# A change to a kernel

A Trainium2 kernel in raw Bass. Each change is traced through the code before it is run; then its result is given, and at the end why.

## The inputs

From the reference program:

~~~python
kernel_name = 'mk_decoder_postln_d1_seqx_r4_2c579a'
~~~

The reference program's inputs, by name, type and shape:

~~~text
x: float32 [8, 512, 256]
ctx_1024: float32 [8, 1024, 256]
L0_attn_Wq: float32 [1024, 256]
L0_attn_Wk: float32 [1024, 256]
L0_attn_Wv: float32 [256, 256]
L0_attn_Wdl: float32 [192, 256]
L0_attn_Wdt: float32 [16, 256]
L0_attn_Wout: float32 [256, 256]
L0_attn_A_log: float32 [16]
L0_attn_dt_bias: float32 [16]
L0_attn_Lp: float32 [16, 12]
L0_attn_ln_g: float32 [256]
L0_attn_ln_b: float32 [256]
L0_xattn_Wq: float32 [256, 256]
L0_xattn_Wk: float32 [256, 256]
L0_xattn_Wv: float32 [256, 256]
L0_xattn_Wo: float32 [256, 256]
L0_xattn_bo: float32 [256]
L0_ffn_gate_w: float32 [32, 256]
L0_ffn_gate_b: float32 [32]
L0_ffn_w1: float32 [32, 257, 1024]
L0_ffn_w2: float32 [32, 1025, 256]
~~~

## The kernel

This version passes the check below. Parts that the changes do not touch are left out, as marked.

~~~python
from contextlib import ExitStack
import numpy as np
import concourse.bass as bass
from concourse import mybir
F32 = mybir.dt.float32
BF16 = mybir.dt.bfloat16
ALU = mybir.AluOpType
ACT = mybir.ActivationFunctionType
AX_X = mybir.AxisListType.X
P = 128
B, T, D = 8, 512, 256
H, S, HD = 16, 64, 16
LV, LEVELS = 12, 10
KV = 1024
E, F = 32, 1024
G = T // P
KD = D // P
PAIRS = H // 2
BLK = 32
BANK = 512
EG = 4
GROUPS = E // EG
FC = F // P
WCOLS = EG * KD * F
assert WCOLS == EG * FC * D
EPS = 1e-5
HL = H * LEVELS
BH = B * H
# ... lines 29 to 36 left out
NCONST = 15
# ... lines 38 to 49 left out
class Shared:
    pass
def negated_abs(nc, out, x):
    return nc.vector.scalar_tensor_tensor(out=out, in0=x, scalar=-1.0, in1=x, op0=ALU.mult, op1=ALU.min)
def log1p_poly(eng, acc, u):
    c = _log1p_coefficients()
    eng.tensor_scalar(acc, u, c[0], None, ALU.mult)
    eng.drain()
    for ck in c[1:]:
        eng.scalar_tensor_tensor(out=acc, in0=acc, scalar=ck, in1=u, op0=ALU.add, op1=ALU.mult)
        eng.drain()
def layer_norm_stats(nc, dve, src, stats, mv):
    for g in range(G):
        nc.vector.bn_stats(stats[:, g, :], src[:, g, :])
    dve.drain()
# ... lines 65 to 70 stand in the diff
        self.index = {s: jobs(names) for s, names in lists.items()}
        sizes = [len(lists[s]) for s in SECTIONS]
        n = dict(zip(SECTIONS, sizes))
        self.per_batch = n["mid"]
        assert self.per_batch % slots == 0
        self.start = {"pro": 0, "first": n["pro"], "mid": n["pro"] + n["first"]}
        self.start["last"] = self.start["mid"] + (B - 2) * n["mid"]
        self.start["tail"] = self.start["last"] + n["last"]
        self.slots = slots
    def slot(self, sec, name):
        return (self.start[sec] + self.index[sec][name]) % self.slots
    def count(self, sec, b, name):
        return self.latest(sec, b, (name, 0))
# ... lines 84 to 90 left out
def sections(eng, body, unrolled=False):
# ... lines 92 to 101 left out
def flags(sec):
    return sec not in ("pro", "tail"), sec in ("mid", "last", "tail"), sec in ("first", "mid")
def sa_pair(sec, i, lag):
# ... lines 105 to 110 stand in the diff
    if section == "pro":
        return ["dl", ("v", 0)], v
    for i in range(PAIRS if now else 4):
        a += [("state", i)] * (sa_pair(section, i, 2) is not None)
        a += [("qk", i)] * now
# ... lines 116 to 121 stand in the diff
    return a, v
ACT_SLOTS, DVE_SLOTS = 2, 2
SA_ACT = Lane({s: sa_jobs(s)[0] for s in SECTIONS}, ACT_SLOTS)
# ... lines 125 to 133 left out
def self_attention(nc, sh, dram):
    with ExitStack() as ctx:
        def sb(name, shape, dt=F32):
# ... lines 137 to 172 stand in the diff
        psV = ctx.enter_context(nc.psum_tensor("psV", [P, DVE_SLOTS, 2 * BANK], F32))
        halves = lambda t: [t[:].rearrange("p a b -> p (a b)")[:, n * T:(n + 1) * T] for n in range(2)]
# ... lines 175 to 178 left out
        dt_loaded, level_loaded, v_loaded = sem("sa_dt_loaded"), sem("sa_level_loaded"), sem("sa_v_loaded")
        qk_loaded, w_loaded, tokens_loaded = sem("sa_qk_loaded"), sem("sa_w_loaded"), sem("sa_tokens_loaded")
        xt_loaded = [sem(f"sa_xt_loaded_{b}") for b in range(B)]
        zeroed, wdt_zeroed, ident_ones, ident_ready = (
            sem("sa_zeroed"), sem("sa_wdt_zeroed"), sem("sa_ident_ones"), sem("sa_ident_ready"))
# ... lines 184 to 187 left out
        act_full, act_evac = sem("sa_act_full"), sem("sa_act_evac")
        dve_full, dve_evac = sem("sa_dve_full"), sem("sa_dve_evac")
        z_ready, expz, poly_ready, lam_used, z_used = (
            sem("sa_z_ready"), sem("sa_expz"), sem("sa_poly_ready"), sem("sa_lam_used"), sem("sa_z_used"))
# ... lines 192 to 197 left out
        rows = lambda name: dram[name].rearrange("(k p) n -> p k n", p=P)
        @block.sync
        def _(sp):
# ... lines 201 to 210 left out
            sp.dma_start(alog[:], dram["A_log"]).then_inc(dt_loaded, 16)
            for b in range(2, B, 2):
                load_x(b)
            sp.dma_start(wv[:], rows("WvT")).then_inc(v_loaded, 16)
            for b in range(1, B, 2):
                load_x(b)
            for dst, src in ((wq, "WqT"), (wk, "WkT")):
                sp.dma_start(dst[:], rows(src)).then_inc(qk_loaded, 16)
            sp.dma_start(wo[:], rows("WoutT")).then_inc(w_loaded, 16)
            for dst, src in ((lng, "ln_g"), (lnb, "ln_b")):
                sp.dma_start(dst[:], dram[src].broadcast_to([P, D])).then_inc(w_loaded, 16)
# ... lines 222 to 227 stand in the diff
                now, prev, nxt = flags(sec)
                def before(i, name):
                    return (name, i - 1) if i else ("before", name, PAIRS - 1)
                def take_a(name, after=None):
                    pe.wait_ge(act_evac, SA_ACT.latest(sec, b, (name, 0), (after, ACT_SLOTS)))
                    return psA[:, SA_ACT.slot(sec, name)]
# ... lines 234 to 236 left out
                def evacuated_a(name):
                    pe.wait_ge(act_evac, SA_ACT.latest(sec, b, (name, ACT_SLOTS)))
                def project_levels(bn):
                    out = take_a("dl")
                    for g in range(G):
                        at = g // 2 * BANK + g % 2 * HL
# ... lines 243 to 338 left out
                def transpose_distances():
                    for n in range(4):
# ... lines 341 to 343 left out
                        for g in range(G):
# ... lines 345 to 350 stand in the diff
                    project_levels(0)
# ... lines 352 to 356 left out
                    pe.wait_ge(zeroed, 3)
                    pe.wait_ge(qk_loaded, 16 * 2)
                    return
                for i in range(PAIRS if now else 4):
# ... lines 361 to 400 left out
                    if i == 7 and sec == "first":
                        pe.wait_ge(w_loaded, 16 * 3)
                    if i == 3 and prev:
                        for r in range(2):
# ... lines 405 to 407 left out
                            for g in range(2):
                                for k in range(KD):
                                    t0 = (2 * r + g) * P
# ... lines 411 to 416 stand in the diff
        def _(act):
            def body(sec, b):
                now, prev, nxt = flags(sec)
                bn = b + 1 if now else 0
                def full(name):
                    act.wait_ge(act_full, SA_ACT.count(sec, b, name))
                    return psA[:, SA_ACT.slot(sec, name)]
# ... lines 424 to 442 left out
                def normalise(r):
                    act.wait_ge(rstd_ready, b * 2 + (r - 1))
                    for g in range(G):
                        dst = n1[:, g, :] if r == 0 else sh.x[:, bass.ds((b - 1) * G, G), :][:, g, :]
# ... lines 447 to 449 left out
                def token_decays():
# ... lines 451 to 453 left out
                    for n in range(4):
                        act.wait_ge(dist_transposed, n + 1)
# ... lines 456 to 461 stand in the diff
                    nc.scalar.activation(alog[:], alog[:], ACT.Exp).then_inc(rate_ready, 1)
# ... lines 463 to 467 left out
                    act.wait_ge(zeroed, 3)
                    return
                for i in range(PAIRS):
# ... lines 471 to 486 left out
                    if i == 1 and sec == "first":
# ... lines 488 to 490 left out
                        nc.scalar.activation(diff[:], diff[:], ACT.Exp, scale=-1.0).then_inc(decay_ready, 1)
# ... lines 492 to 499 left out
                    if i == 5 and nxt:
# ... lines 501 to 506 stand in the diff
        @block.gpsimd
        def _(pool):
            nc.gpsimd.memset(wdt[:], 0.0).then_inc(wdt_zeroed, 1)
# ... lines 510 to 526 left out
            def body(sec, b):
# ... lines 528 to 618 left out
                for i in range(PAIRS):
# ... lines 620 to 625 left out
                    if i == 7 and sec == "first":
                        pool.wait_ge(w_loaded, 16 * 3)
# ... lines 628 to 635 left out
                    if i == 5 and prev:
# ... lines 637 to 642 stand in the diff
            hg = lambda t: t.rearrange("p (h g) -> p h g", g=G)
            lamv = lam[:].rearrange("p g h l -> p h g l")
            def body(sec, b):
                now, prev, nxt = flags(sec)
                bn = b + 1 if now else 0
                def full(name):
                    dve.wait_ge(dve_full, SA_DVE.count(sec, b, name))
                    return psV[:, SA_DVE.slot(sec, name)]
# ... lines 651 to 711 left out
                def decay_sums():
# ... lines 713 to 722 left out
                    nc.vector.tensor_scalar(dt_g, dt_g, alog[:, 0:1], -1.0, ALU.mult, ALU.mult)
                    dve.drain()
# ... lines 725 to 730 stand in the diff
                    dve.wait_ge(dt_loaded, 16 * 3)
# ... lines 732 to 736 left out
                    dve.wait_ge(zeroed, 3)
# ... lines 738 to 742 left out
                for i in range(PAIRS):
# ... lines 744 to 788 left out
                    if i == 5 and nxt:
# ... lines 790 to 809 stand in the diff
    for j in range(EG):
        e = bass.ds(e0 + j, 1)
        if which == 1:
            src = dram["w1"][e, 0:D, :].rearrange("o (p k) n -> p (o k n)", k=KD)
# ... lines 814 to 837 stand in the diff
        return a, v
    now, prev, nxt = section != "tail", section != "first", section in ("first", "mid")
# ... lines 840 to 861 left out
CA_ACT = Lane({s: ca_jobs(s)[0] for s in SECTIONS}, 2)
# ... lines 863 to 865 left out
def cross_attention(nc, sh, dram):
    with ExitStack() as ctx:
        def sb(name, shape, dt=F32):
# ... lines 869 to 883 stand in the diff
        mx = sb("mx", [P, 2, 16, 2])
        nm, nr = sb("nm", [P, 16]), sb("nr", [P, 16])
        NM = sb("NM", [P, 8, 16], BF16)
# ... lines 887 to 893 left out
        P8p, mgp = sb("P8", [P, T]), sb("mg", [P, D])
        P8, mg = P8p[0:E], mgp[0:E]
        m8, nm8, sume, rsum = sb("m8", [E, 8]), sb("nm8", [E, 1]), sb("sume", [E, 1]), sb("rsum", [E, 1])
        P8T = sb("P8T", [P, G, E])
# ... lines 898 to 961 stand in the diff
                             nmT[:]).then_inc(nm_stacked, 16)
# ... lines 963 to 975 stand in the diff
                    else:
                        for q in range(QUADS):
                            sp.wait_ge(stacked[q], (b + 1) * STACKED)
                        load_group_weights(sp, sh, dram, 1, 0, 0)
# ... lines 980 to 986 stand in the diff
                    sp.wait_ge(p8_ready, b)
# ... lines 988 to 1000 stand in the diff
                        load_group_weights(sp, sh, dram, 1, 1, EG)
                        sp.wait_ge(av_done, B * STEPS)
                        load_group_weights(sp, sh, dram, 2, 1, EG)
            sections(sp, body)
            sp.wait_ge(p8_saved, 16 * (B + 1))
        @block.tensor
        def _(pe):
            def body(sec, b):
                now, prev, nxt = flags(sec)
                def take_a(name, after=None):
                    pe.wait_ge(act_evac, CA_ACT.latest(sec, b, (name, 0), (after, 2)))
                    return psA[:, CA_ACT.slot(sec, name)]
# ... lines 1013 to 1015 left out
                def evacuated_a(name):
                    pe.wait_ge(act_evac, CA_ACT.count(sec, b, name) + 2)
                def transpose_x(name, src):
                    out = take_a(name)
                    for k in range(KD):
                        for g in range(G):
                            last = nc.tensor.transpose(out[:, k * T + g * P:k * T + (g + 1) * P],
                                                       src[:, g, k * P:(k + 1) * P], sh.ident[:])
                    last.then_inc(act_full, 1)
                def project_k(hk):
                    out = take_a(("k", hk))
                    for n in range(2):
                        for k in range(KD):
                            last = nc.tensor.matmul(out[:, n * BANK:(n + 1) * BANK], wk[:, k, hk * P:(hk + 1) * P],
                                                    cT[:, k, n * BANK:(n + 1) * BANK], start=(k == 0), stop=(k == KD - 1))
                    last.then_inc(act_full, 1)
                def project_q():
                    out = take_a("q", after="x1T")
                    for hk in range(2):
                        for k in range(KD):
                            last = nc.tensor.matmul(out[:, hk * T:(hk + 1) * T], wq[:, k, hk * P:(hk + 1) * P], x1T[:, k, :],
                                                    start=(k == 0), stop=(k == KD - 1))
                    last.then_inc(act_full, 1)
                def project_v(hv):
                    out = take_a(("v", hv))
                    for c in range(KT):
                        for k in range(KD):
                            last = nc.tensor.matmul(out[:, c * P:(c + 1) * P], cT[:, k, c * P:(c + 1) * P],
                                                    wv[:, k, hv * P:(hv + 1) * P], start=(k == 0), stop=(k == KD - 1))
                    last.then_inc(act_full, 1)
                def max_scores(pos, *ks):
# ... lines 1047 to 1049 left out
                    for k in ks:
                        out = take_v(max_step(pos)[0][k])
                        hh = 4 * (q % 2) + pos % KT // 2
                        g, half = 2 * (pos % 2) + k // 2, k % 2
# ... lines 1054 to 1056 left out
                def max_transpose(pos):
                    for name in max_step(pos)[1]:
                        done = (pos // KT - 1)
                        pe.wait_ge(nm_ready, b * QUADS + done + 1)
                        out = take_v(name)
# ... lines 1062 to 1078 stand in the diff
                        return CA_ACT.count("pro", 0, ("v", 0)) + 2
                    if sec == "last":
# ... lines 1081 to 1083 left out
                def o_transposes(bb, q):
                    out = take_v(("otr", q))
                    pe.wait_ge(acc_evac, bb * QUADS + q + 2)
                    for g in range(G):
# ... lines 1088 to 1117 stand in the diff
                    maxima = now and (nxt or s + LEAD < STEPS)
                    if maxima:
# ... lines 1120 to 1192 left out
        def _(act):
            act.nop().then_inc(act_evac, 2)
            act.nop().then_inc(acc_evac, 1)
            act.nop().then_inc(x2_copied, 1)
            def body(sec, b):
                now, prev, nxt = flags(sec)
                def full(name):
                    act.wait_ge(act_full, CA_ACT.count(sec, b, name))
                    return psA[:, CA_ACT.slot(sec, name)]
                def to_rows(name, dst):
# ... lines 1203 to 1212 stand in the diff
                    evac_whole(hk, ("k", hk))
                def evac_q():
                    evac_whole(2, "q")
                def evac_v(hv):
# ... lines 1217 to 1227 stand in the diff
                    if now:
                        for pp in range(2):
                            src = full(("s", s, pp))
                            if pp == 0 and (s >= 2 or prev):
                                act.wait_ge(av_done, per_batch(sec, b, STEPS, s - 1))
                            nc.scalar.activation(Pr[:, (2 * s + pp) % 4, :], src, ACT.Exp, scale=CA_SCALE
                                                 ).then_inc(act_evac, 1)
# ... lines 1235 to 1259 left out
                    if s % KT == 0 and ((now and s) or (prev and s == 0)):
                        bb, q = (b, s // KT - 1) if s else (b - 1, 3)
                        act.wait_ge(av_done, (bb * QUADS + q + 1) * KT)
                        nc.scalar.copy(OT[:], acc[:]).then_inc(acc_evac, 1)
# ... lines 1264 to 1278 stand in the diff
                last.then_inc(bo_added, 1)
# ... lines 1280 to 1287 stand in the diff
                        last = nc.gpsimd.tensor_tensor(xs[:, g], xb(b + 1)[:, g], zero[:].broadcast_to([P, D]), ALU.add)
                    last.then_inc(xs_ready, 1)
                    pool.drain()
# ... lines 1291 to 1312 stand in the diff
                    dve.wait_ge(dve_full, CA_DVE.count(sec, b, name))
                    return psV[:, CA_DVE.slot(sec, name)]
# ... lines 1315 to 1340 left out
                def outputs(q):
# ... lines 1342 to 1345 left out
                    for g in range(G):
                        last = nc.vector.tensor_tensor(ov[:, g, 4 * q:4 * q + 4], src[:, g, :, 0:HD],
                                                       rec[:, g].unsqueeze(2).broadcast_to([P, 4, HD]), ALU.mult)
# ... lines 1349 to 1358 stand in the diff
                    return
# ... lines 1360 to 1370 left out
                                nc.vector.tensor_tensor(o2[:, g, :], full(("wo", g))[:, 0:D], xb(b - 1)[:, g, :], ALU.add
                                                        ).then_inc(dve_evac, 1)
# ... lines 1373 to 1418 left out
        def sb(name, shape, dt=F32):
            return ctx.enter_context(nc.sbuf_tensor(name, shape, dt))
        def sem(name):
            return ctx.enter_context(nc.semaphore(name))
        w1 = [t[:].rearrange("p (e k f) -> p e k f", e=EG, k=KD) for t in sh.w1]
        w2 = [t[:].rearrange("p (e c d) -> p e c d", e=EG, c=FC) for t in sh.w2]
# ... lines 1425 to 1441 left out
        b1_full, b1_ready, zeroed, mg_ready = sem("ex_b1"), sem("ex_b1_ready"), sem("ex_zeroed"), sem("ex_mg")
# ... lines 1443 to 1445 left out
        full, summed, var, rstd_ready, y_ready, saved = (
            sem("co_full"), sem("co_summed"), sem("co_var"), sem("co_rstd"), sem("co_y"), sem("co_saved"))
# ... lines 1448 to 1635 left out
def decoder_layer(nc, dram, out):
    sh = Shared()
    with ExitStack() as ctx:
        sh.x = ctx.enter_context(nc.sbuf_tensor("x_tok", [P, B * G, D], F32))
        sh.ident = ctx.enter_context(nc.sbuf_tensor("ident", [P, P], F32))
        sh.identb = ctx.enter_context(nc.sbuf_tensor("identb", [P, P], BF16))
        sh.mhalf = ctx.enter_context(nc.sbuf_tensor("mhalf", [P, 8], F32))
# ... lines 1643 to 1658 stand in the diff
    return np.ascontiguousarray(w.reshape(D, QUADS, 4, HD).transpose(0, 1, 3, 2)).reshape(D, D)
def kernel(**inputs):
# ... lines 1661 to 1665 left out
    arrays = {
# ... lines 1667 to 1672 left out
        "dt_bias": np.ascontiguousarray(np.tile(a["L0_attn_dt_bias"], B)[:, None]),
# ... lines 1674 to 1680 left out
    dram = {n: nc.dram_tensor("in_" + n, v.shape, mybir.dt.from_np(v.dtype), kind="ExternalInput").ap()
            for n, v in arrays.items()}
# ... lines 1683 to 1686 left out
~~~

## The check

Each version is built for the chip and then run in the instruction-level simulator with its race detector on. The run must end, and the outputs must be finite and agree with the reference within bounds. A version can fail by a data race, a semaphore race, a deadlock, NaN or inf, wrong values, a read of memory that it has not written, or a refusal by the build. The simulator fills memory that was never written with NaN and refuses most reads of bytes that still belong to an earlier tile.

## Change 1, to the kernel above

~~~diff
--- before.py
+++ after.py
@@ -65,6 +65,79 @@
     for g in range(G):
         last = nc.vector.bn_aggr(mv[:, g, :], stats[:, g, :])
     return last
+class Region:
+    def __init__(self, tensor):
+        self.tensor, self.at = tensor, 0
+    def take(self, *shape, dt=F32):
+        n = int(np.prod(shape)) * (2 if dt == BF16 else 4) // 4
+        ap = self.tensor[:, self.at:self.at + n]
+        self.at += n
+        assert self.at <= WCOLS
+        names = [f"n{k}" for k in range(len(shape))]
+        sizes = {n: v for n, v in zip(names[1:], shape[1:])}
+        ap = ap.bitcast(BF16) if dt == BF16 else ap
+        return ap if len(shape) == 1 else ap.rearrange(f"p ({' '.join(names)}) -> p {' '.join(names)}", **sizes)
+QUADS, KT = 4, KV // P
+STEPS = QUADS * KT
+LEAD = 12
+TAIL_STEPS = 30
+CA_SCALE = HD ** -0.5
+ROWS = 6 * HD
+Q_PARTS = (0, 0, 0, 1, 1, 2)
+K_PARTS = (0, 1, 2, 0, 1, 0)
+STACKED = 16 * 2 * len(Q_PARTS)
+OUTPUTS, X1T, PROJECT_V1, PROJECT_Q, MERGE, PROJECT_O, NORM = 1, 0, 1, 4, 2, 4, 7
+PROJECT_K, X2T, COPY_X2, GATE, GATE_EXP, TOP8, TOP8_T, PICK, PICK_T = (7, 12), 9, 10, 12, 14, 20, 21, 28, 29
+PROJECT_V0 = 20
+def cross_buffers(nc, sh, ctx):
+    def sem(name):
+        return ctx.enter_context(nc.semaphore(name))
+    c = sh.ca = Shared()
+    early, half, scores, values = Region(sh.w1[0]), Region(sh.w2[0]), Region(sh.w1[1]), Region(sh.w2[1])
+    c.QP, c.R = early.take(2, 3, T, dt=BF16), early.take(KV)
+    c.cT, c.wq, c.KP = early.take(KD, KV), early.take(KD, D), early.take(2, 3, KV, dt=BF16)
+    c.Kst, c.Qst = zip(*((r.take(8, KV, dt=BF16), r.take(8, T, dt=BF16)) for r in (half, scores)))
+    c.x1T, c.xs = half.take(KD, T), half.take(G, D)
+    c.wk, c.wv = scores.take(KD, D), scores.take(KD, D)
+    c.Vc = values.take(KT, H, BLK)
+    c.Pr = values.take(4, 2 * T)
+    c.zero = ctx.enter_context(nc.sbuf_tensor("zero", [P, 1], F32))
+    c.qk_loaded, c.ctx_loaded, c.wv_loaded = sem("ca_wqk"), sem("ca_ctx"), sem("ca_wv")
+    c.whole_ready, c.parts_ready = sem("ca_whole_ready"), sem("ca_parts_ready")
+    c.stacked = [sem(f"ca_stacked_{q}") for q in range(QUADS)]
+    c.vc_zeroed, c.kst_filled = sem("ca_vc_zeroed"), sem("ca_kst_filled")
+def parts(c, eng, ops, n, count, pieces=1):
+    eng.wait_ge(c.whole_ready, count)
+    def cut(t, m):
+        w = KV // pieces
+        if n < 2:
+            return t[:, m * w:(m + 1) * w]
+        return t if pieces == 1 else t[:, m * w // T, m * w % T:m * w % T + w]
+    if n < 2:
+        high, mid, low, r = c.KP[:, n, 0, :], c.KP[:, n, 1, :], c.KP[:, n, 2, :], c.R[:]
+    else:
+        high, mid, low = c.QP[:, :, 0, :], c.QP[:, :, 1, :], c.QP[:, :, 2, :]
+        r = c.R[:].rearrange("p (h t) -> p h t", h=2)
+    zeros = c.zero[:].broadcast_to([P, KV // pieces])
+    if n == 2 and pieces == 1:
+        zeros = c.zero[:].unsqueeze(2).broadcast_to([P, 2, T])
+    for m in range(pieces):
+        ops.tensor_tensor(cut(high, m), cut(r, m), zeros, ALU.add)
+    eng.drain()
+    for m in range(pieces):
+        ops.tensor_tensor(cut(r, m), cut(r, m), cut(high, m), ALU.subtract)
+    eng.drain()
+    for m in range(pieces):
+        ops.tensor_tensor(cut(mid, m), cut(r, m), zeros, ALU.add)
+    eng.drain()
+    for m in range(pieces):
+        ops.tensor_tensor(cut(low, m), cut(r, m), cut(mid, m), ALU.subtract)
+    eng.drain().then_inc(c.parts_ready, 1)
+def stack(c, sp, q):
+    hk, heads, rows = q // 2, slice(4 * (q % 2), 4 * (q % 2) + 4), slice(64 * (q % 2), 64 * (q % 2) + 64)
+    for r in range(6):
+        sp.dma_start(c.Kst[hk][r:ROWS:6, heads], c.KP[rows, hk, K_PARTS[r], :]).then_inc(c.stacked[q], 16)
+        sp.dma_start(c.Qst[hk][r:ROWS:6, heads], c.QP[rows, hk, Q_PARTS[r], :]).then_inc(c.stacked[q], 16)
 SECTIONS = ("pro", "first", "mid", "last", "tail")
 class Lane:
     def __init__(self, lists, slots):
@@ -105,6 +178,7 @@
     now, prev, _ = flags(sec)
     p = i - lag
     return (p if now else None) if p >= 0 else (p + PAIRS if prev else None)
+CROSS_JOBS = {0: ["x1T"], 1: ["cq"], 3: [("ck", 0), ("ck", 1)]}
 def sa_jobs(section):
     now, prev, nxt = flags(section)
     a, v = [], []
@@ -116,6 +190,7 @@
         a += ["yT"] * (i == 2 and prev)
         a += [("ktok", i)] * (sa_pair(section, i, 1) is not None)
         a += ["dl"] * (i == 0 and nxt) + [("v", 1)] * (i == 2 and now) + [("v", 0)] * (i == 5 and nxt)
+        a += CROSS_JOBS.get(i, []) if section == "tail" else []
         v += [("score", i)] * (sa_pair(section, i, 1) is not None)
         v += [("far", i)] * (sa_pair(section, i, 2) is not None)
         v += [("out", 0), ("out", 1)] * (i == 3 and prev)
@@ -137,36 +212,33 @@
             return ctx.enter_context(nc.sbuf_tensor(name, shape, dt))
         def sem(name):
             return ctx.enter_context(nc.semaphore(name))
-        wq, wk = sb("wq", [P, KD, H * S]), sb("wk", [P, KD, H * S])
-        wv, wdl, wo = sb("wv", [P, KD, D]), sb("wdl", [P, KD, HL]), sb("wo", [P, KD, D])
+        ca = sh.ca
+        XT = Region(sh.w1[0]).take(B, KD, T)
+        first, second, third = Region(sh.w1[1]), Region(sh.w2[0]), Region(sh.w2[1])
+        QK, LF, NEAR = first.take(4, 2 * T), first.take(H, G, BLK), first.take(H, G, BLK)
+        wq, wk = second.take(KD, H * S), second.take(KD, H * S)
+        EB, EA, BL = second.take(H * G, 16), second.take(H * G, 8), second.take(5, H * G)
+        second.at = 6144
+        diff = second.take(H, G, BLK)
+        zl, ul, lam, DL = third.take(G, H, LEVELS), third.take(G * HL), third.take(G, H, LEVELS), third.take(G, HL)
+        wv, wdl, wdt, cgb = third.take(KD, D), third.take(KD, HL), third.take(KD, 3 * H), third.take(H, G)
+        sh.cgT = third.take(G, BH)
+        third.at = 4096
+        Y, YT, o, n1 = third.take(G, H * HD), third.take(KD, T), third.take(G, D), third.take(G, D)
+        wo = sb("wo", [P, KD, D])
         lp = sb("lp", [P, HL])
         lng, lnb = sb("lng", [P, D]), sb("lnb", [P, D])
-        XT = sb("XT", [P, B, KD, T])
-        wdt, dtb, alog = sb("wdt", [P, KD, 3 * H]), sb("dtb", [P, 1]), sb("alog", [P, 1])
-        DL = sb("DL", [P, G, HL])
+        dtb, alog = sb("dtb", [P, 1]), sb("alog", [P, 1])
         V = sb("V", [P, G, D])
-        zl = sb("zl", [P, G, H, LEVELS])
-        ul = sb("ul", [P, G * HL])
-        lam = sb("lam", [P, G, H, LEVELS])
         LC = sb("LC", [P, ZERO + 1])
         VPF = sb("VPF", [P, G, 5, H])
         VP = sb("VP", [P, 2, G, 5, 2 * HD])
         upper = sb("upper", [P, G, H, 4])
         CF = sb("CF", [P, G, 4, H])
-        diff = sb("diff", [P, H, G, BLK])
-        cgb = sb("cgb", [P, H, G])
-        EA, EB = sb("EA", [P, H * G, 8]), sb("EB", [P, H * G, 16])
-        BL = sb("BL", [P, 5, H * G])
-        LF = sb("LF", [P, H, G, BLK])
-        NEAR = sb("NEAR", [P, H, G, BLK])
-        QK = sb("QK", [P, 4, 2 * T])
         Kt = sb("Kt", [P, T])
         Mst = sb("Mst", [P, SLOTS, HD])
         WT = sb("WT", [P, 2, 2, G, BLK])
         tmp = sb("tmp", [P, G, 4, 2 * HD])
-        Y = sb("Y", [P, G, H * HD])
-        YT = sb("YT", [P, KD, T])
-        o, n1 = sb("o", [P, G, D]), sb("n1", [P, G, D])
         stats, mv = sb("stats", [P, G, 6]), sb("mv", [P, G, 2])
         rstd, shift = sb("rstd", [P, G, 1]), sb("shift", [P, G, 1])
         psA = ctx.enter_context(nc.psum_tensor("psA", [P, ACT_SLOTS, 2 * BANK], F32))
@@ -222,6 +294,15 @@
             for b in range(B):
                 sp.dma_start(sh.x[:, G * b:G * (b + 1), :], dram["x"][b].rearrange("(g p) d -> p g d", p=P)
                              ).then_inc(tokens_loaded, 16)
+            sp.wait_ge(act_full, SA_ACT.count("last", B - 1, ("qk", 0)))
+            sp.dma_start(ca.wq[:], rows("cWqT")).then_inc(ca.qk_loaded, 16)
+            sp.dma_start(ca.cT[:], dram["ctxT"][:, 0:KV].rearrange("(k p) t -> p k t", p=P)).then_inc(ca.ctx_loaded, 16)
+            sp.wait_ge(act_full, SA_ACT.count("last", B - 1, ("qk", PAIRS - 1)))
+            sp.dma_start(ca.wk[:], rows("cWkT")).then_inc(ca.qk_loaded, 16)
+            sp.dma_start(ca.wv[:], rows("cWvT")).then_inc(ca.wv_loaded, 16)
+            sp.wait_ge(ca.parts_ready, 2)
+            stack(ca, sp, 0)
+            stack(ca, sp, 1)
         @block.tensor
         def _(pe):
             def body(sec, b):
@@ -345,6 +426,29 @@
                             last = nc.tensor.transpose(bank(BANKS_DIST[n])[:, g * P:(g + 1) * P],
                                                        dist[:, n, g * P:(g + 1) * P], sh.ident[:])
                         last.then_inc(dist_transposed, 1)
+                def cross_tokens():
+                    out = take_a("x1T")
+                    for k in range(KD):
+                        for g in range(G):
+                            last = nc.tensor.transpose(out[:, k * T + g * P:k * T + (g + 1) * P],
+                                                       sh.x[:, g, k * P:(k + 1) * P], sh.ident[:])
+                    last.then_inc(act_full, 1)
+                def cross_queries():
+                    pe.wait_ge(ca.qk_loaded, 16 * 2)
+                    out = take_a("cq")
+                    evacuated_a("x1T")
+                    for hk in range(2):
+                        for k in range(KD):
+                            last = nc.tensor.matmul(out[:, hk * T:(hk + 1) * T], ca.wq[:, k, hk * P:(hk + 1) * P],
+                                                    ca.x1T[:, k, :], start=(k == 0), stop=(k == KD - 1))
+                    last.then_inc(act_full, 1)
+                def cross_keys(hk):
+                    out = take_a(("ck", hk))
+                    for n in range(2):
+                        for k in range(KD):
+                            last = nc.tensor.matmul(out[:, n * BANK:(n + 1) * BANK], ca.wk[:, k, hk * P:(hk + 1) * P],
+                                                    ca.cT[:, k, n * BANK:(n + 1) * BANK], start=(k == 0), stop=(k == KD - 1))
+                    last.then_inc(act_full, 1)
                 if sec == "pro":
                     pe.wait_ge(level_loaded, 16 * 3)
                     pe.wait_ge(xt_loaded[0], 16)
@@ -411,6 +515,15 @@
                                     last = nc.tensor.matmul(out[:, g * D:(g + 1) * D], YT[:, k, t0:t0 + P], wo[:, k, :],
                                                             start=(k == 0), stop=(k == KD - 1))
                             last.then_inc(dve_full, 1)
+                    if sec == "tail":
+                        if i == 0:
+                            cross_tokens()
+                        if i == 1:
+                            cross_queries()
+                        if i == 3:
+                            pe.wait_ge(ca.ctx_loaded, 16)
+                            cross_keys(0)
+                            cross_keys(1)
             sections(pe, body, unrolled=True)
             pe.drain()
         @block.scalar
@@ -456,6 +569,12 @@
                         last = nc.scalar.copy(sh.dec[:, :, n, :], bank(BANKS_DIST[n]).rearrange("p (g c) -> p g c", g=G))
                     last.then_inc(dec_ready, 1)
                     act.drain().then_inc(dve_evac, DVE_SLOTS)
+                def cross_whole(name, count):
+                    src = full(name)
+                    if count:
+                        act.wait_ge(ca.parts_ready, count)
+                    nc.scalar.copy(ca.R[:], src).then_inc(act_evac, 1)
+                    act.drain().then_inc(ca.whole_ready, 1)
                 if sec == "pro":
                     act.nop().then_inc(act_evac, ACT_SLOTS)
                     act.wait_ge(dt_loaded, 16 * 3)
@@ -501,6 +620,14 @@
                         distances()
                     if i == 6 and nxt:
                         decays()
+                    if sec == "tail" and i == 0:
+                        nc.scalar.copy(ca.x1T[:].rearrange("p k t -> p (k t)"), full("x1T")).then_inc(act_evac, 1)
+                    if sec == "tail" and i == 1:
+                        cross_whole("cq", 0)
+                    if sec == "tail" and i == 4:
+                        cross_whole(("ck", 0), 1)
+                    if sec == "tail" and i == 6:
+                        cross_whole(("ck", 1), 2)
                     if i == 7 and prev:
                         normalise(1)
             sections(act, body)
@@ -637,6 +764,15 @@
                         scale_by_lng()
                     if i == 7 and prev:
                         layer_norm_factors(1)
+                    if i == 1 and sec == "tail":
+                        pool.wait_ge(lam_used, B)
+                        pool.wait_ge(act_full, SA_ACT.count("last", B - 1, ("qk", PAIRS - 1)))
+                        nc.gpsimd.memset(ca.Vc[:], 0.0)
+                        pool.drain()
+                        nc.gpsimd.memset(ca.Vc[:, :, :, HD:HD + 1], 1.0).then_inc(ca.vc_zeroed, 1)
+                        pool.drain()
+                        nc.gpsimd.memset(ca.Kst[0][ROWS:ROWS + 32], -1.0).then_inc(ca.kst_filled, 1)
+                        pool.drain()
             sections(pool, body)
         @block.vector
         def _(dve):
@@ -725,6 +861,7 @@
                     nc.vector.tensor_tensor_scan(out=cg, data0=ones, data1=dt_g, initial=0.0, op0=ALU.mult, op1=ALU.add
                                                  ).then_inc(cg_ready, 1)
                 if sec == "pro":
+                    nc.vector.memset(ca.zero[:], 0.0)
                     dve.wait_ge(level_loaded, 16 * 3)
                     dve.wait_ge(expz, 1)
                     log1p_poly(nc.vector, lam[:].rearrange("p g h l -> p (g h l)"), ul[:])
@@ -790,20 +927,12 @@
                         level_factors()
                     if i == 7 and nxt:
                         block_factors()
+                    if sec == "tail" and i == 1:
+                        parts(ca, dve, nc.vector, 2, 1)
+                    if sec == "tail" and i == 4:
+                        parts(ca, dve, nc.vector, 0, 2)
             sections(dve, body)
             dve.drain()
-class Region:
-    def __init__(self, tensor):
-        self.tensor, self.at = tensor, 0
-    def take(self, *shape, dt=F32):
-        n = int(np.prod(shape)) * (2 if dt == BF16 else 4) // 4
-        ap = self.tensor[:, self.at:self.at + n]
-        self.at += n
-        assert self.at <= WCOLS
-        names = [f"n{k}" for k in range(len(shape))]
-        sizes = {n: v for n, v in zip(names[1:], shape[1:])}
-        ap = ap.bitcast(BF16) if dt == BF16 else ap
-        return ap if len(shape) == 1 else ap.rearrange(f"p ({' '.join(names)}) -> p {' '.join(names)}", **sizes)
 def load_group_weights(sp, sh, dram, which, n, e0):
     dst = sh.w1[n][:] if which == 1 else sh.w2[n][:]
     dst = dst.rearrange("p (e c) -> p e c", e=EG)
@@ -814,24 +943,12 @@
         else:
             src = dram["w2"][e, 0:F, :].rearrange("o (p c) n -> p (o c n)", c=FC)
         sp.dma_start(dst[:, j, :], src).then_inc((sh.w1_loaded if which == 1 else sh.w2_loaded)[n], 16)
-QUADS, KT = 4, KV // P
-STEPS = QUADS * KT
-LEAD = 12
-TAIL_STEPS = 30
-CA_SCALE = HD ** -0.5
-ROWS = 6 * HD
-Q_PARTS = (0, 0, 0, 1, 1, 2)
-K_PARTS = (0, 1, 2, 0, 1, 0)
-STACKED = 16 * 2 * len(Q_PARTS)
-OUTPUTS, X1T, PROJECT_V1, PROJECT_Q, MERGE, PROJECT_O, NORM = 1, 0, 1, 4, 2, 4, 7
-PROJECT_K, X2T, COPY_X2, GATE, GATE_EXP, TOP8, TOP8_T, PICK, PICK_T = (7, 12), 9, 10, 12, 14, 20, 21, 28, 29
-PROJECT_V0 = 20
 def max_step(pos):
     return [("m", pos, k) for k in range(4)], ([("nmT", pos // KT - 1)] if pos % KT == 0 and pos else [])
 def ca_jobs(section):
     a, v = [], []
     if section == "pro":
-        a = ["x1T", "q", ("k", 0), ("k", 1), ("v", 0)]
+        a = [("v", 0)]
         for pos in range(LEAD):
             m, n = max_step(pos)
             v += m + n
@@ -869,15 +986,10 @@
             return ctx.enter_context(nc.sbuf_tensor(name, shape, dt))
         def sem(name):
             return ctx.enter_context(nc.semaphore(name))
-        early, half, scores, values = Region(sh.w1[0]), Region(sh.w2[0]), Region(sh.w1[1]), Region(sh.w2[1])
-        KP, QP = early.take(2, 3, KV, dt=BF16), early.take(2, 3, T, dt=BF16)
-        R, cT, wq = early.take(KV), early.take(KD, KV), early.take(KD, D)
-        Kst, Qst = zip(*((r.take(8, KV, dt=BF16), r.take(8, T, dt=BF16)) for r in (half, scores)))
-        x1T, xs = half.take(KD, T), half.take(G, D)
-        wk, wv = scores.take(KD, D), scores.take(KD, D)
-        Vc = values.take(KT, H, BLK)
-        Pr = values.take(4, 2 * T)
-        wo, zero = sb("cwo", [P, KD, D]), sb("zero", [P, 1])
+        ca = sh.ca
+        KP, QP, R, cT, wq, Kst, Qst, x1T, xs, wk, wv, Vc, Pr, zero = (
+            ca.KP, ca.QP, ca.R, ca.cT, ca.wq, ca.Kst, ca.Qst, ca.x1T, ca.xs, ca.wk, ca.wv, ca.Vc, ca.Pr, ca.zero)
+        wo = sb("cwo", [P, KD, D])
         gw = sb("gw", [P, KD, E])
         gb, bo = sb("gb", [E, 1]), sb("bo", [P, D])
         x2T, oT = sb("x2T", [P, KD, T]), sb("oT", [P, KD, T])
@@ -898,64 +1010,30 @@
         psA = ctx.enter_context(nc.psum_tensor("cpsA", [P, 2, 2 * BANK], F32))
         psV = ctx.enter_context(nc.psum_tensor("cpsV", [P, 3, BANK], F32))
         acc = ctx.enter_context(nc.psum_tensor("cacc", [P, BANK], F32))
-        qk_loaded, w_loaded, ctx_loaded, zeroed = sem("ca_wqk"), sem("ca_w"), sem("ca_ctx"), sem("ca_zeroed")
+        ctx_loaded, whole_ready, parts_ready, stacked = ca.ctx_loaded, ca.whole_ready, ca.parts_ready, ca.stacked
+        w_loaded, zeroed = sem("ca_w"), sem("ca_zeroed")
         act_full, act_evac = sem("ca_act_full"), sem("ca_act_evac")
         dve_full, dve_evac = sem("ca_dve_full"), sem("ca_dve_evac")
-        whole_ready, parts_ready = sem("ca_whole_ready"), sem("ca_parts_ready")
-        stacked = [sem(f"ca_stacked_{q}") for q in range(QUADS)]
         nm_ready, nmt_ready, nm_stacked = sem("ca_nm_ready"), sem("ca_nmt_ready"), sem("ca_nm_stacked")
         av_done, acc_evac, o_ready = sem("ca_av_done"), sem("ca_acc_evac"), sem("ca_o_ready")
         var, rstd_ready = sem("ca_var"), sem("ca_rstd")
         bo_added, x2_ready, x2_copied, xs_ready = sem("ca_bo_added"), sem("ca_x2"), sem("ca_x2_copied"), sem("ca_xs")
         l_ready, e_ready, p8_ready, p8_saved = sem("ca_l"), sem("ca_e"), sem("ca_p8"), sem("ca_p8_saved")
         block = ctx.enter_context(nc.Block())
-        def parts(eng, ops, n, count, pieces=1):
-            eng.wait_ge(whole_ready, count)
-            def cut(t, c):
-                w = KV // pieces
-                if n < 2:
-                    return t[:, c * w:(c + 1) * w]
-                return t if pieces == 1 else t[:, c * w // T, c * w % T:c * w % T + w]
-            if n < 2:
-                high, mid, low, r = KP[:, n, 0, :], KP[:, n, 1, :], KP[:, n, 2, :], R[:]
-            else:
-                high, mid, low = QP[:, :, 0, :], QP[:, :, 1, :], QP[:, :, 2, :]
-                r = R[:].rearrange("p (h t) -> p h t", h=2)
-            zeros = zero[:].broadcast_to([P, KV // pieces])
-            if n == 2 and pieces == 1:
-                zeros = zero[:].unsqueeze(2).broadcast_to([P, 2, T])
-            for c in range(pieces):
-                ops.tensor_tensor(cut(high, c), cut(r, c), zeros, ALU.add)
-            eng.drain()
-            for c in range(pieces):
-                ops.tensor_tensor(cut(r, c), cut(r, c), cut(high, c), ALU.subtract)
-            eng.drain()
-            for c in range(pieces):
-                ops.tensor_tensor(cut(mid, c), cut(r, c), zeros, ALU.add)
-            eng.drain()
-            for c in range(pieces):
-                ops.tensor_tensor(cut(low, c), cut(r, c), cut(mid, c), ALU.subtract)
-            eng.drain().then_inc(parts_ready, 1)
         ctx_b = lambda b: dram["ctxT"][:, bass.ds(b * KV, KV)].rearrange("(k p) t -> p k t", p=P)
         xb = lambda b: sh.x[:, bass.ds(b * G, G), :]
         @block.sync
         def _(sp):
-            for dst, src in ((wq, "cWqT"), (wk, "cWkT")):
-                sp.dma_start(dst[:], dram[src].rearrange("(k p) n -> p k n", p=P)).then_inc(qk_loaded, 16)
-            sp.dma_start(cT[:], ctx_b(0)).then_inc(ctx_loaded, 16)
-            for dst, src in ((wv, "cWvT"), (wo, "cWoT"), (gw, "gateT")):
+            for dst, src in ((wo, "cWoT"), (gw, "gateT")):
                 sp.dma_start(dst[:], dram[src].rearrange("(k p) n -> p k n", p=P)).then_inc(w_loaded, 16)
             sp.dma_start(bo[:], dram["bo"].broadcast_to([P, D])).then_inc(w_loaded, 16)
             sp.dma_start(gb[:], dram["gate_b"]).then_inc(w_loaded, 16)
-            def stack(b, q, free=None):
-                hk, heads, rows = q // 2, slice(4 * (q % 2), 4 * (q % 2) + 4), slice(64 * (q % 2), 64 * (q % 2) + 64)
+            def stack_later(b, q, free):
                 if free is not None:
                     sp.wait_ge(act_full, free)
                 if q == 0:
                     sp.wait_ge(parts_ready, b * 3 + 2)
-                for r in range(6):
-                    sp.dma_start(Kst[hk][r:ROWS:6, heads], KP[rows, hk, K_PARTS[r], :]).then_inc(stacked[q], 16)
-                    sp.dma_start(Qst[hk][r:ROWS:6, heads], QP[rows, hk, Q_PARTS[r], :]).then_inc(stacked[q], 16)
+                stack(ca, sp, q)
             def stack_max(b, q):
                 sp.wait_ge(nmt_ready, b * QUADS + q + 1)
                 sp.dma_start(Qst[q // 2][ROWS:ROWS + 3, 4 * (q % 2):4 * (q % 2) + 4, :].rearrange("p h t -> p (h t)"),
@@ -963,13 +1041,11 @@
             def body(sec, b):
                 now, prev, nxt = flags(sec)
                 if sec == "pro":
-                    stack(0, 0)
                     sp.wait_ge(parts_ready, 3)
-                    stack(0, 1)
+                    stack(ca, sp, 2)
                     stack_max(0, 0)
-                    stack(0, 2)
                 if now:
-                    stack(b, 3, free=CA_ACT.count(sec, b, ("s", 0, 1)) if prev else None)
+                    stack_later(b, 3, free=CA_ACT.count(sec, b, ("s", 0, 1)) if prev else None)
                     sp.wait_ge(act_full, CA_ACT.count(sec, b, ("v", 1)))
                     if nxt:
                         sp.dma_start(cT[:], ctx_b(b + 1)).then_inc(ctx_loaded, 16)
@@ -980,7 +1056,7 @@
                     stack_max(b, 1)
                     stack_max(b, 2)
                     if nxt:
-                        stack(b + 1, 0, free=CA_ACT.count(sec, b, ("s", 8, 1)))
+                        stack_later(b + 1, 0, free=CA_ACT.count(sec, b, ("s", 8, 1)))
                 if nxt:
                     sp.wait_ge(parts_ready, b * 3 + 6)
                 if prev:
@@ -988,13 +1064,13 @@
                     sp.dma_start(sh.p8_dram[:, bass.ds((b - 1) * T, T)], P8).then_inc(p8_saved, 16)
                 if now:
                     if nxt:
-                        stack(b + 1, 1, free=CA_ACT.count(sec, b, ("s", 16, 1)))
+                        stack_later(b + 1, 1, free=CA_ACT.count(sec, b, ("s", 16, 1)))
                     else:
                         sp.wait_ge(act_full, CA_ACT.count(sec, b, ("s", 16, 1)))
                         load_group_weights(sp, sh, dram, 2, 0, 0)
                     stack_max(b, 3)
                     if nxt:
-                        stack(b + 1, 2, free=CA_ACT.count(sec, b, ("s", 24, 1)))
+                        stack_later(b + 1, 2, free=CA_ACT.count(sec, b, ("s", 24, 1)))
                         stack_max(b + 1, 0)
                     else:
                         sp.wait_ge(act_full, CA_ACT.count(sec, b, ("s", STEPS - 1, 1)))
@@ -1062,17 +1138,17 @@
                         nc.tensor.transpose(out[:, 0:P // 2].bitcast(BF16), NM[:].rearrange("p a b -> p (a b)"),
                                             sh.identb[:]).then_inc(dve_full, 1)
                 def values(bb, s):
-                    q, c = s // KT, s % KT
-                    if c == 0:
+                    q, chunk = s // KT, s % KT
+                    if chunk == 0:
                         pe.wait_ge(acc_evac, bb * QUADS + q + 1)
                         if q == 0:
                             pe.wait_ge(act_evac, v0_evacuated(bb))
                         if q == 2:
                             evacuated_a(("v", 1))
                     for jj in range(4):
-                        last = nc.tensor.matmul(acc[BLK * jj:BLK * (jj + 1), :], Vc[:, c, 4 * q + jj, :],
+                        last = nc.tensor.matmul(acc[BLK * jj:BLK * (jj + 1), :], Vc[:, chunk, 4 * q + jj, :],
                                                 Pr[:, (2 * s + jj // 2) % 4, (jj % 2) * T:(jj % 2 + 1) * T],
-                                                start=(c == 0), stop=(c == KT - 1))
+                                                start=(chunk == 0), stop=(chunk == KT - 1))
                     last.then_inc(av_done, 1)
                 def v0_evacuated(bb):
                     if sec == "first":
@@ -1088,30 +1164,26 @@
                         last = nc.tensor.transpose(out[:, g * P:(g + 1) * P], OT[:, g * P:(g + 1) * P], sh.ident[:])
                     last.then_inc(dve_full, 1)
                 if sec == "pro":
-                    transpose_x("x1T", sh.x[:, 0:G, :])
-                    pe.wait_ge(qk_loaded, 16 * 2)
-                    project_q()
-                    pe.wait_ge(ctx_loaded, 16)
-                    project_k(0)
-                    project_k(1)
-                    pe.wait_ge(w_loaded, 16 * 5)
-                    project_v(0)
-                    pe.wait_ge(zeroed, 4)
                     for pos in range(LEAD):
                         max_scores(pos, 0, 1, 2, 3)
                         max_transpose(pos)
+                        if pos == 1:
+                            pe.wait_ge(ca.wv_loaded, 16)
+                            project_v(0)
+                    pe.wait_ge(w_loaded, 16 * 4)
+                    pe.wait_ge(ca.kst_filled, 2)
                     return
                 for s in range(STEPS if now else TAIL_STEPS):
-                    q, c = s // KT, s % KT
+                    q, chunk = s // KT, s % KT
                     if now:
-                        if c == 0:
+                        if chunk == 0:
                             pe.wait_ge(nm_stacked, (b * QUADS + q + 1) * 16)
                         def score_pair(pp):
                             out = take_a(("s", s, pp))
                             for n in range(2):
                                 hh = 4 * (q % 2) + 2 * pp + n
                                 last = nc.tensor.matmul(out[:, n * T:(n + 1) * T],
-                                                        Kst[q // 2][0:ROWS + 3, hh, c * P:(c + 1) * P],
+                                                        Kst[q // 2][0:ROWS + 3, hh, chunk * P:(chunk + 1) * P],
                                                         Qst[q // 2][0:ROWS + 3, hh, :], start=True, stop=True)
                             last.then_inc(act_full, 1)
                         score_pair(0)
@@ -1203,10 +1275,7 @@
                     nc.scalar.copy(dst[:].rearrange("p k t -> p (k t)"), full(name)).then_inc(act_evac, 1)
                 def evac_whole(n, name):
                     src = full(name)
-                    if sec != "pro":
-                        act.wait_ge(parts_ready, (b + 1) * 3 + (n + 1) % 3)
-                    elif n < 2:
-                        act.wait_ge(parts_ready, n + 1)
+                    act.wait_ge(parts_ready, (b + 1) * 3 + (n + 1) % 3)
                     nc.scalar.copy(R[:], src).then_inc(act_evac, 1)
                     act.drain().then_inc(whole_ready, 1)
                 def evac_k(hk):
@@ -1217,11 +1286,7 @@
                     src = full(("v", hv)).rearrange("p (c h d) -> p c h d", c=KT, d=HD)
                     nc.scalar.copy(Vc[:, :, 8 * hv:8 * hv + 8, 0:HD], src).then_inc(act_evac, 1)
                 if sec == "pro":
-                    to_rows("x1T", x1T)
-                    evac_q()
-                    evac_k(0)
-                    evac_k(1)
-                    act.wait_ge(zeroed, 4)
+                    act.wait_ge(ca.vc_zeroed, 1)
                     evac_v(0)
                     return
                 for s in range(STEPS if now else TAIL_STEPS):
@@ -1264,15 +1329,12 @@
             sections(act, body)
         @block.gpsimd
         def _(pool):
-            for t in (Vc, NM, P8p, mgp):
-                nc.gpsimd.memset(t[:], 0.0)
+            for t in (NM, P8p, mgp):
+                last = nc.gpsimd.memset(t[:], 0.0)
+            last.then_inc(zeroed, 1)
+            parts(ca, pool, nc.gpsimd, 1, 3, pieces=4)
+            nc.gpsimd.memset(Kst[1][ROWS:ROWS + 32], -1.0).then_inc(ca.kst_filled, 1)
             pool.drain()
-            nc.gpsimd.memset(Vc[:, :, :, HD:HD + 1], 1.0).then_inc(zeroed, 1)
-            pool.drain()
-            for k in Kst:
-                nc.gpsimd.memset(k[ROWS:ROWS + 32], -1.0).then_inc(zeroed, 1)
-            pool.drain()
-            pool.wait_ge(zeroed, 4)
             def add_bo(b):
                 for g in range(G):
                     last = nc.gpsimd.tensor_tensor(xb(b)[:, g], xb(b)[:, g], bo[:], ALU.add)
@@ -1280,8 +1342,7 @@
             def body(sec, b):
                 now, prev, nxt = flags(sec)
                 if sec == "pro":
-                    pool.wait_ge(w_loaded, 16 * 5)
-                    pool.wait_ge(act_full, CA_ACT.count("pro", 0, "x1T"))
+                    pool.wait_ge(w_loaded, 16 * 4)
                     add_bo(0)
                 if nxt:
                     for g in range(G):
@@ -1291,22 +1352,20 @@
                     add_bo(b + 1)
                     for q in range(QUADS):
                         pool.wait_ge(stacked[q], b * STACKED + STACKED)
-                    parts(pool, nc.gpsimd, 2, b * 3 + 4, pieces=4)
+                    parts(ca, pool, nc.gpsimd, 2, b * 3 + 4, pieces=4)
                 if prev:
                     pool.wait_ge(var, b)
                     nc.gpsimd.tensor_tensor(rstd[:, :, 0], mv[:, :, 1], sh.eps[:, 0:G], ALU.add)
                     pool.drain()
                     nc.gpsimd.tensor_tensor(rstd[:, :, 0], rstd[:, :, 0], sh.mhalf[:, 0:G], ALU.pow).then_inc(rstd_ready, 1)
                 if nxt:
-                    parts(pool, nc.gpsimd, 0, b * 3 + 5, pieces=4)
-                    parts(pool, nc.gpsimd, 1, b * 3 + 6, pieces=4)
+                    parts(ca, pool, nc.gpsimd, 0, b * 3 + 5, pieces=4)
+                    parts(ca, pool, nc.gpsimd, 1, b * 3 + 6, pieces=4)
             sections(pool, body)
         @block.vector
         def _(dve):
             dve.nop().then_inc(dve_evac, 3)
             dve.nop().then_inc(p8_saved, 16)
-            nc.vector.memset(zero[:], 0.0)
-            dve.drain().then_inc(zeroed, 1)
             def body(sec, b):
                 now, prev, nxt = flags(sec)
                 def full(name):
@@ -1349,10 +1408,8 @@
                     dve.drain().then_inc(o_ready, 1)
                     dve.nop().then_inc(dve_evac, 1)
                 if sec == "pro":
-                    for count, n in enumerate((2, 0, 1)):
-                        parts(dve, nc.vector, n, count + 1)
-                    dve.wait_ge(w_loaded, 16 * 5)
-                    dve.wait_ge(zeroed, 4)
+                    dve.wait_ge(zeroed, 1)
+                    dve.wait_ge(w_loaded, 16 * 4)
                     for pos in range(LEAD):
                         max_jobs(pos, 0, 1, 2, 3)
                         max_rows(pos)
@@ -1643,16 +1700,16 @@
         sh.eps = ctx.enter_context(nc.sbuf_tensor("eps", [P, 8], F32))
         sh.mT = ctx.enter_context(nc.sbuf_tensor("mT", [P, KD, E, B], F32))
         sh.p8_dram = nc.dram_tensor("p8_scratch", (E, B * T), F32, kind="Internal").ap()
-        with ExitStack() as attn:
-            sh.dec = attn.enter_context(nc.sbuf_tensor("dec", [P, G, 4, BH], F32))
-            sh.cgT = attn.enter_context(nc.sbuf_tensor("cgT", [P, G, BH], F32))
-            sh.tconst = attn.enter_context(nc.sbuf_tensor("tconst", [P, NCONST], F32))
-            self_attention(nc, sh, dram)
         with ExitStack() as weights:
             sh.w1, sh.w2 = ([weights.enter_context(nc.sbuf_tensor(f"w{k}_{n}", [P, WCOLS], F32)) for n in range(2)]
                             for k in (1, 2))
             sh.w1_loaded, sh.w2_loaded = ([weights.enter_context(nc.semaphore(f"w{k}_loaded_{n}")) for n in range(2)]
                                           for k in (1, 2))
+            cross_buffers(nc, sh, weights)
+            with ExitStack() as attn:
+                sh.dec = attn.enter_context(nc.sbuf_tensor("dec", [P, G, 4, BH], F32))
+                sh.tconst = attn.enter_context(nc.sbuf_tensor("tconst", [P, NCONST], F32))
+                self_attention(nc, sh, dram)
             cross_attention(nc, sh, dram)
             experts_and_combine(nc, sh, dram, out)
 def _heads_inner(w):
~~~

### Trace

1. Hunks, in order.
   - 65: `Region` and the constants move up, `cross_buffers` is new, `parts` and `stack` become module level. The `early` region is reordered to QP, R, cT, wq, KP.
   - 105/116: `CROSS_JOBS` adds x1T, cq, ck0, ck1 to the tail list of the ACT lane.
   - 137: self-attention buffers become views of `sh.w1`/`sh.w2`.
   - 222: SP loads ca.wq, cT, wk, wv and stacks 0 and 1.
   - 345/411: PE gets `cross_tokens`, `cross_queries`, `cross_keys` at tail i = 0, 1, 3.
   - 456/501: ACT copies x1T and R.
   - 637: Pool fills Vc and rows 96 to 127 of Kst[0].
   - 725/790: DVE clears `zero` and runs `parts` at i = 1 and 4.
   - 814 to 1349: the cross prologue shrinks to one ACT job, with new counts for w_loaded, zeroed, kst_filled.
   - 1643: the weights are allocated outside `attn`.

2. Sizes, in fp32 columns of 8192.
   - w1[0]: XT takes 8·2·512 = 8192. QP 0–1536, R –2560, cT –4608, wq –5120, KP –8192.
   - w1[1]: QK 0–4096, LF –6144, NEAR –8192, against Kst[1] 0–4096, Qst[1] –6144, wk –6656, wv –7168.
   - w2[0]: wq, wk 0–4096, EB –5120, EA –5632, BL –5952, diff 6144–8192, against Kst[0] 0–4096, Qst[0] –6144, x1T –7168, xs –8192.
   - w2[1]: zl 640, ul 1280, lam 1920, DL 2560, wv 3072, wdl 3392, wdt 3488, cgb 3552, cgT 4064, which is below `third.at = 4096`; Y to n1 end at 8192. Vc is 0–4096, Pr 4096–8192.
   - No region exceeds 8192, and within each phase none overlaps itself.

3. Does cT or ca.wq land on live XT? XT batch b is columns 1024b to 1024b+1023. cT and wq cover 2560–5120, batches 2 to 4. SP first waits for act_full of ("qk", 0) in "last", when PE projects batch 7. The matmuls complete in order, so batches 2 to 4 have been read. KP covers batches 5 to 7 and is written only by `parts(ca, dve, nc.vector, 0, 2)`, after the tail's ck0.

4. Does wk/wv land on live NEAR? They cover NEAR columns 0–1024. With G·BLK = 128 columns a head these are heads 0 to 7, pairs 0 to 3 if pairs are consecutive heads. SP waits for ("qk", 7) of "last". The DVE lane has two slots, and at i = 4 to 6 two jobs per i (score lag 1, far lag 2). At i = 6 PE takes the slot for score of pair 5, so the jobs of i = 5 have at least begun to be evacuated, and those of i = 4 (score of pair 3) are done. Pair 7's columns, 1792–2048, lie outside wk and wv. The NEAR reads themselves are left out; on the printed shapes this closes.

5. Kst[0] rows 96–127 lie on the old wq/wk. Pool waits for `SA_ACT.count("last", B - 1, ("qk", PAIRS - 1))`, the last projection. Could ("ktok", 7) at tail i = 0 still read wk? Its body is left out. QK keeps four slots, which suits a transpose from QK, but no line shows it. This remains an open risk.

6. Vc over zl … cgT. The wait `lam_used, B` covers lam. The old wv is last read by ("v", 1) at i = 2 of "last", before qk 7 on PE. DL, cgb, cgT feed the `nxt` steps, which end in batch 6. Their readers are left out; no printed line contradicts it. Y, YT, o, n1 are above 4096 and meet only Pr, written in the next block.

7. x1T over diff: ACT writes at tail i = 0, after `full("x1T")`. diff is produced for the next batch under `nxt`, last for batch 7 during batch 6; its readers are left out. Qst[0] over EB, EA, BL is written by `stack` after parts_ready 2, that is after DVE's tail i = 4; the last lagged pair is at i = 1.

8. Job order. Tail: i = 0 state 6, ktok 7, x1T; i = 1 state 7, cq; i = 2 yT; i = 3 ck0, ck1. PE issues each cross job at the end of the same i and its loop does reach 3. ACT takes x1T at 0, cq at 1, ck0 at 4, ck1 at 6, in list order with yT at a middle i. `evacuated_a("x1T")` waits for count + 2, matching the initial nop of ACT_SLOTS.

9. Is there a cycle? DVE at the end of i = 1 waits for whole_ready 1, from ACT i = 1, from PE cq, which needs wq and wk by DMA after qk 7. ACT i = 4 needs parts_ready 1 (DVE i = 1) and ck0. DVE i = 4 needs whole_ready 2. ACT i = 6 needs parts_ready 2. Every edge points to an equal or earlier i, ahead of the waiting line in program order. Pool's waits are on earlier sections.

10. Handover counts. After the tail whole_ready = 3 and parts_ready = 2. Cross Pool's `parts(ca, pool, nc.gpsimd, 1, 3, pieces=4)` raises parts_ready to 3; SP waits for 3, then stacks hk = 1. For b = 0 `evac_whole` waits (b+1)·3 + (n+1)%3 = 3 for q, 4 and 5 for k, as Pool gives 4, 5, 6. stacked[0..1] reach 192 from the earlier block; their semaphores and buffers live in `weights`, so DMAs still in flight hit no freed bytes.

11. Removed waits. `zeroed` 4 is split: vc_zeroed for ACT, kst_filled 2 for PE before the first score, zeroed 1 for DVE. Its increment sits on the third memset; each Pool core runs its share in order, and completion needs all eight cores, so the first two memsets are covered. w_loaded has 4 DMAs: wo, gw, bo, gb, hence 64. wv has its own wait before project_v(0). ctx_loaded was met on PE before cross_keys. add_bo(0) lost its x1T wait, but x1T is now a job of the earlier block. `zero` is written by DVE in the self prologue, before either user.

12. Lane parity: the cross prologue goes from 5 jobs to 1, both odd, and latest/slot derive from the list. ("v", 0) takes slot 0; `v0_evacuated` still names it.

13. Is sh.x batch 0 final when PE transposes it? ACT's `normalise(1)` writes it at i = 7 of batch 1; the tail's act_evac wait follows by six batches.

14. Space: four weights of 32 KiB and x_tok of 32 KiB, plus dec 8 KiB and the small buffers. LC and Mst depend on unseen constants, so the total cannot be formed; the seven large buffers moved into the regions offset most of the growth. PSUM stays at 8 banks per block. Operands are legal: Pool touches only SBUF, and memsets start at partition 96.

15. Weighing: no printed line yields a certain fault. The riskiest accesses are the Kst[0] memset over wk, held by the qk 7 wait, and wk over NEAR, whose reads are left out. Should it fail, a data race through a left-out reader would be first, then lack of space. The forecast is a pass.

Verdict before the run: it passes the check (chance of passing: 73 in 100).

### Result

The version passed the check.

## Why change 1 passed

A near version failed with a data race:

~~~text
RaceCondition: Serialization hazard (Pool instruction with Q7 core 6 writing SBUF partitions 96-111 then Pool instruction with Q7 core 0 writing SBUF partitions 96-111): the earlier instruction is Pool instruction #486 and engine Pool is only synchronized with Pool instructions through #485 when the current instruction issues; two Q7 cores both reading, or both writing, the same 16 SBUF partitions at the same time can corrupt data and hang the Pool engine (seen on trn2 hardware). Make the Pool engine wait for the earlier instruction's completion before it issues the current one.
Earlier instruction:
[cut]
~~~

From that version to this one:

~~~diff
--- before.py
+++ after.py
@@ -771,5 +771,7 @@
                         pool.drain()
                         nc.gpsimd.memset(ca.Vc[:, :, :, HD:HD + 1], 1.0).then_inc(ca.vc_zeroed, 1)
+                        pool.drain()
                         nc.gpsimd.memset(ca.Kst[0][ROWS:ROWS + 32], -1.0).then_inc(ca.kst_filled, 1)
+                        pool.drain()
             sections(pool, body)
         @block.vector
@@ -1333,4 +1335,5 @@
             parts(ca, pool, nc.gpsimd, 1, 3, pieces=4)
             nc.gpsimd.memset(Kst[1][ROWS:ROWS + 32], -1.0).then_inc(ca.kst_filled, 1)
+            pool.drain()
             def add_bo(b):
                 for g in range(G):
~~~

The easiest place to break is the new Pool sequence in the tail. `nc.gpsimd.memset(ca.Vc[:, :, :, HD:HD + 1], 1.0)` covers 128 partitions from 0, so core 6 writes 96–111. `nc.gpsimd.memset(ca.Kst[0][ROWS:ROWS + 32], -1.0)` starts at 96, and cores are counted from the operand's start, so core 0 writes 96–111 and core 1 writes 112–127. The bytes are disjoint, but two Q7 cores write the same 16 partitions. The deciding rule comes from the message: Pool must wait for the earlier instruction's completion.

The `pool.drain()` between the two memsets supplies that wait. The near version lacks it, and its order, core 6 then core 0, fits this pair; #486 is likely the ones memset, since the rest of the message is cut. The Trainium skill's GPSIMD engine reference says consecutive Pool instructions are no barrier between cores, and its PSUM page says a drain waits for an idle engine.

The drains after each `Kst` memset guard the opposite order, core 0 then core 6, against a later full-height Pool write. Removing only those was not run. Before `Kst[1]`, `eng.drain().then_inc(c.parts_ready, 1)` already closes the previous operation.

The trace in hindsight. The forecast was right, but the trace missed the sharpest risk. Step 14 noted that the memsets "start at partition 96" and only judged them legal; step 15 ranked `Kst[0]` over `wk`, a PE ordering question, and `wk` over `NEAR` as riskiest. Neither the core map nor any `pool.drain()` beside a `Kst` memset was traced.

One step is too broad: step 3 says KP "is written only by" DVE's `parts(ca, dve, nc.vector, 0, 2)`, but that holds for the self-attention block alone. Pool's `parts(ca, pool, nc.gpsimd, 1, 3, pieces=4)` also writes `KP` in the next block, where `XT` is no longer used, so the step's conclusion stands. The region ends of 8192, `STACKED` of 192 and the parts_ready values 3 to 6 recount correctly.

Steps 4, 5, 6 and 7 rested on left-out readers of `NEAR`, `wk`, `DL`, `cgb`, `cgT` and `diff`; step 14 left the space sum open. The pass settles these doubts for the build and the simulated run: the program fits and no race was reported. It settles nothing about the chip.

To carry over. When a change puts a Pool instruction whose operand starts at a nonzero partition beside full-height Pool instructions, count the Q7 cores from each operand's start and check for a completion wait on both sides, even where the bytes are disjoint.
